# A change to a kernel

A Trainium2 kernel in raw Bass. Each change is traced through the code before it is run; then its result is given, and at the end why.

## The inputs

From the reference program:

~~~python
kernel_name = 'mk_sandwich_d1_jaxref_r8_3e604d'
~~~

The reference program's inputs, by name, type and shape:

~~~text
L0_attn_x: float32 [16, 512, 128]
L0_attn_Wr: float32 [128, 128]
L0_attn_Wk: float32 [128, 128]
L0_attn_Wv: float32 [128, 128]
L0_attn_Wo: float32 [128, 128]
L0_attn_r_mu: float32 [128]
L0_attn_k_mu: float32 [128]
L0_attn_v_mu: float32 [128]
L0_attn_w: float32 [128]
L0_attn_u: float32 [128]
L0_ffn_gate_W: float32 [8, 128]
L0_ffn_w1_e: float32 [8, 128, 512]
L0_ffn_w3_e: float32 [8, 128, 512]
L0_ffn_w2_e: float32 [8, 512, 128]
L0_ffn_w1_s: float32 [8, 128, 64]
L0_ffn_w3_s: float32 [8, 128, 64]
L0_ffn_w2_s: float32 [8, 64, 128]
~~~

## The kernel

This version passes the check below. Parts that the changes do not touch are left out, as marked.

~~~python
from contextlib import ExitStack
import concourse.bass as bass
from concourse import mybir
F32 = mybir.dt.float32
F32R = mybir.dt.float32r
BF16 = mybir.dt.bfloat16
I32 = mybir.dt.int32
ALU = mybir.AluOpType
ACT = mybir.ActivationFunctionType
AX_X = mybir.AxisListType.X
P = 128
EPS = 1e-5
LOWEST = -3.0e38
CONSTS = 21
def wait(eng, sem, value):
    if isinstance(value, int) and value <= 0:
        return
    eng.wait_ge(sem, value)
class Own:
    def __init__(self, eng, sem, per, step, passed=None):
        self.eng, self.sem, self.per, self.base, self.n, self.passed = eng, sem, per, step * per, 0, passed
    def did(self, ins):
        self.n += 1
        ins.then_inc(self.sem, 1)
    def settle(self):
        self.eng.wait_ge(self.sem, self.base + self.n)
        if self.passed is not None:
            self.eng.sem_inc(self.passed, 1)
    def end(self):
        assert self.n == self.per, (self.n, self.per)
def pipeline(eng, count, skew, step, turn=2, new_turn=lambda: None):
    first, last = skew + skew % 2 + 2, count - count % 2
    last -= (last - first) % turn
    for t in range(first):
        step(t, t % turn, t // turn)
    with eng.Fori(0, (last - first) // turn) as i:
        new_turn()
        for n in range(first, first + turn):
            step(turn * i + n, n % turn, i + n // turn)
    new_turn()
    for t in range(last, count + skew):
        step(t, t % turn, t // turn)
def within(t, count):
    return not isinstance(t, int) or 0 <= t < count
def wait_turns(eng, sems, amount, n, at):
    if isinstance(n, int):
        wait(eng, sems[at], amount * (n // len(sems)))
    else:
        eng.wait_ge(sems[at], amount // len(sems) * (n - at))
def build(nc, x_d, Wr_d, Wk_d, Wv_d, Wo_d, rmu_d, kmu_d, vmu_d, w_d, u_d,
          gate_d, w1_d, w3_d, w2_d, w1s_d, w3s_d, w2s_d, out_d):
    NB, T, D = x_d.shape
    E, _, F = w1_d.shape
    NS, _, FS = w1s_d.shape
    J = T // P
    C = F // P
    SEL = 2
    TOK = NB * T
    GROUPS = [(0, 1), (1, 4)] + [(b, b + 4) for b in range(4, NB, 4)]
    SPLITS = 2 * E + 2
# ... lines 61 to 64 left out
    XW = D + 2
# ... lines 66 to 72 left out
    with ExitStack() as ctx:
        def sb(name, shape, dt=F32):
            return ctx.enter_context(nc.sbuf_tensor(name, shape, dt))
        def sem(name):
            return ctx.enter_context(nc.semaphore(name))
        def sem2(name):
            return [sem(name + "_even"), sem(name + "_odd")]
        bank = [ctx.enter_context(nc.psum_tensor(f"bank{n}", [P, 512], F32)) for n in range(8)]
# ... lines 81 to 91 left out
        gateT = sb("gateT", [P, E])
# ... lines 93 to 99 left out
        ident = sb("ident", [P, P])
# ... lines 101 to 109 left out
        xT = sb("xT", [P, 2, T + 2])
# ... lines 111 to 120 left out
        an = sb("an", [P, J, D])
        xf = sb("xf", [P, 2, J, XW])
        xfT = sb("xfT", [P, 2, T])
# ... lines 124 to 127 left out
        st3 = sb("st3", [P, J, 6])
        mv3 = sb("mv3", [P, 2, J, 2])
        veps3, nmean3 = sb("veps3", [P, 2, J]), sb("nmean3", [P, 2, J])
        rstd3, nbias3 = sb("rstd3", [P, 2, J]), sb("nbias3", [P, 2, J])
# ... lines 132 to 134 left out
        rstd2, nbias2 = sb("rstd2", [P, J]), sb("nbias2", [P, J])
        lmax = sb("lmax", [P, J])
        ldiff = sb("ldiff", [P, J, E])
        expl = sb("expl", [P, 2, J * E])
# ... lines 139 to 176 left out
        sg = xT[:, 0, 0:F]
        h = ek
        hT = th
        ys = sb("ys", [P, 2, D])
        yrow = sb("yrow", [P, 4], I32)
        fxT = xfT
        fxTh, fxTl = w13h[:, 0, :, :], w13l[:, 0, :, :]
        fsg = ek
        fh = enk
        y2 = w2[:, 0:4, :, :].rearrange("p (q n) c d -> p q (n c d)", q=2).rearrange("p q (j n) -> p q j n", j=J)
        acc, acc2, fn = xn, ekcnt[:, :, :].rearrange("p q (j d) -> p q j d", d=D), xT[:, 0, 0:J * D].rearrange("p (j d) -> p j d", d=D)
        res = y
        consts, consts0 = sem("consts"), sem("consts0")
# ... lines 190 to 196 stand in the diff
        ln2_stats, ln2_rstd = sem("ln2_stats"), sem("ln2_rstd")
        xn_ready, xT_psum, xT_ready = sem("xn_ready"), sem("xT_psum"), sem("xT_ready")
        rk_psum, v_psum, exps_ready = sem("rk_psum"), sem("v_psum"), sem("exps_ready")
        ekcnt_ready, y_ready, attn_psum, an_ready = sem("ekcnt_ready"), sem("y_ready"), sem("attn_psum"), sem("an_ready")
        xf_ready, xfT_psum, xfT_ready = sem("xf_ready"), sem("xfT_psum"), sem("xfT_ready")
        logits_psum, ldiff_ready, expl_ready = sem("logits_psum"), sem("ldiff_ready"), sem("expl_ready")
        both_ready, rank_psum, idx_ready = sem("both_ready"), sem("rank_psum"), sem("idx_ready")
        pads_ready, table_ready = sem("pads_ready"), sem("table_ready")
        padded, padded_unused = sem("padded"), sem("padded_unused")
        xs_in, ys_out = [sem(f"xs_in{n}") for n in range(4)], sem2("ys_out")
        xsT_psum, xsTh_ready, xsT_ready = sem("xsT_psum"), sem("xsTh_ready"), sem("xsT_ready")
        g_psum, u_psum, silu_ready, h_ready = sem("g_psum"), sem("u_psum"), sem("silu_ready"), sem("h_ready")
        hT_psum, hT_ready, y_psum, ys_ready = sem("hT_psum"), sem("hT_ready"), sem("y_psum"), sem("ys_ready")
        yrow_ready = sem("yrow_ready")
        f_in, y2_in, out_done = sem2("f_in"), sem2("y2_in"), sem2("out_done")
        fxTh_ready, fxT_ready = sem("fxTh_ready"), sem("fxT_ready")
# ... lines 213 to 219 stand in the diff
        ps_xT, ps_xfT, ps_r, ps_k, ps_attn, ps_small = (bank[n] for n in (0, 1, 2, 3, 6, 7))
        ps_v = (bank[4], bank[5])
        ps_logits = ps_small[:, 0:J * E]
        ps_rank = ps_small[:, J * E:2 * J * E]
        ps_total = ps_small[:, 2 * J * E:2 * J * E + E]
        ps_xsT, ps_g, ps_u, ps_hT, ps_y = (bank[n] for n in (0, 1, 2, 3, 4))
        ps_fg, ps_fu, ps_sh = bank[0:2], bank[2:4], bank[4:6]
        def xcols(b):
            v = x_all[:, b, :] if isinstance(b, int) else x_all[:, bass.ds(b, 1), :].rearrange("p a n -> p (a n)")
            return v.rearrange("p (j d) -> p j d", d=D)
        def weight(n):
            half = E // 2
            raw_w = stage[:, n // half % 2, n % half, :]
            if n >= 2 * E:
# ... lines 234 to 242 stand in the diff
        def _(sp):
            for n, wd in enumerate((Wr_d, Wk_d, Wv_d, Wo_d)):
                sp.dma_start(raw[:, n, :], wd).then_inc(w_small, 16)
            sp.dma_start(xcols(0), x_t[0]).then_inc(x_in[0], 16)
            sp.dma_start(gate_raw[:, :], gate_d).then_inc(w_small, 16)
            for n, vd in enumerate((rmu_d, kmu_d, vmu_d)):
                sp.dma_start(mu[:, n:n + 1], vd.rearrange("(d a) -> d a", a=1)).then_inc(w_small, 16)
            sp.dma_start(wvec[:, :], w_d.rearrange("(d a) -> d a", a=1)).then_inc(w_small, 16)
            sp.dma_start(uvec[:, :], u_d.rearrange("(d a) -> d a", a=1)).then_inc(w_small, 16)
            def load_x(g):
                for b in range(*GROUPS[g]):
                    sp.dma_start(xcols(b), x_t[b]).then_inc(x_in[g], 16)
            def load_w13(n):
                wait(sp, lo_ready, E // 2 * (n - 1))
                if n == 4:
                    for k, wd in enumerate((w1s_d, w3s_d)):
                        sp.dma_start(stage[:, n % 2, k, :].rearrange("p (n f) -> p n f", f=FS), wd.rearrange("n d f -> d n f"))\
                          .then_inc(w13_in[n], 16)
                else:
# ... lines 262 to 281 stand in the diff
                sp.dma_start(xs_d[bass.ds(row, P), :], zrow[:, :]).then_inc(padded, 16)
            sp.wait_ge(table_ready, 1)
            for q in range(2):
                sp.wait_ge(scattered[q], NB // 2 * SEL * J * 16)
            sp.wait_ge(padded, E * 16)
            sp.wait_ge(padded_unused, 16)
            def load_slot(k, at, turn):
                if within(k, SLOTS):
                    wait(sp, xsT_psum, k - 3)
                    wait(sp, yrow_ready, k - 3)
                    row = sp.value_load(slot_row[0:1, k:k + 1] if isinstance(k, int) else slot_row[0:1, bass.ds(k, 1)],
                                        min_val=0, max_val=ROWS - P)
                    sp.dma_start(xs[:, at, :], xs_d[bass.ds(row, P), :]).then_inc(xs_in[at], 16)
            pipeline(sp, SLOTS, 4, load_slot, turn=4)
            for q in range(2):
                sp.wait_ge(xfT_out[q], NB // 2 * 16)
            def carry(n, par, half):
                if within(n, NB):
                    wait(sp, fxT_ready, n - 1)
                    sp.dma_start(fxT[:, par, :], xfT_d[n * P:(n + 1) * P, :] if isinstance(n, int)
                                 else xfT_d[bass.ds(n * P, P), :]).then_inc(f_in[par], 16)
                if isinstance(n, int) and n == 1:
                    for q in range(2):
                        sp.wait_ge(ys_out[q], SLOTS // 2 * 16)
                b = n - 1
                if within(b, NB):
                    wait(sp, shared_used, b - 1)
                    src = ys_t[b] if isinstance(b, int) else ys_t[bass.ds(b, 1)].rearrange("a p j d -> p (a j) d")
                    sp.dma_start(y2[:, 1 - par, :, :], src).then_inc(y2_in[1 - par], 16)
                o = n - 4
                if within(o, NB):
                    sp.wait_ge(res_ready, o + 1)
                    dst = out_t[o] if isinstance(o, int) else out_t[bass.ds(o, 1)].rearrange("a p j d -> p (a j) d")
                    sp.dma_start(dst, res[:, par, :].rearrange("p (j d) -> p j d", d=D)).then_inc(out_done[par], 16)
            pipeline(sp, NB, 4, carry)
            for q in range(2):
                sp.wait_ge(out_done[q], NB // 2 * 16)
        @block.gpsimd
        def _(pool):
            g = nc.gpsimd
            g.memset(ident[:, :], 0.0).then_inc(consts0, 1)
# ... lines 323 to 342 left out
            for q in range(2):
                numbers(xf[:, q, :, D], [[2 * P, J]], base=2 * T * (q - 2), per_partition=2)
            pool.wait_ge(consts0, 2)
            const(g.affine_select(out=ident[:, :], in_=ident[:, :], compare_op=ALU.not_equal, fill=1.0, base=0,
# ... lines 347 to 353 left out
            def rsqrt(me, stats_sem, count, ve, nm, rs, nb, done, width):
                pool.wait_ge(stats_sem, count)
                pool.sem_inc(pool_passed, 1)
                me.did(g.tensor_tensor(rs, ve, mhalf[:, 0:width], ALU.pow))
                me.settle()
                g.tensor_tensor(nb, nm, rs, ALU.mult).then_inc(done, 1)
                me.end()
            def rsqrt1(g):
                tiles = slice(GROUPS[g][0] * J, GROUPS[g][1] * J)
                rsqrt(Own(pool, own["pool1"], 1, g, pool_passed), ln1_stats, g + 1,
                      veps1[:, tiles], nmean1[:, tiles], rstd1[:, tiles], nbias1[:, tiles], ln1_rstd,
# ... lines 365 to 399 stand in the diff
                pool.indirect_dma_start(ys_d[:, :], bass.IndirectOffsetOnAxis(ap=yrow[:, at:at + 1], axis=0),
                                        ys[:, at % 2, :], None, bounds_check=SEL * TOK - 1, oob_is_err=False)\
                    .then_inc(ys_out[at % 2], 16)
            pipeline(pool, SLOTS, 0, spread, turn=4)
            def last_norm(b, par, half):
                if within(b, NB):
                    rsqrt(Own(pool, own["poolf"], 1, b, pool_passed), fstats, b + 1,
                          veps2[:, :], nmean2[:, :], rstd2[:, :], nbias2[:, :], frstd, J)
            pipeline(pool, NB, 0, last_norm)
        @block.scalar
        def _(act):
            s = nc.scalar
            act.wait_ge(w_small, 160)
            s.activation(eu[:, :], uvec[:, :], ACT.Exp).then_inc(setup_act, 1)
            act.wait_ge(setup_dve, 2)
            s.activation(decay[:, :], wfull[:, :], ACT.Exp, scale=-1.0).then_inc(setup_act, 1)
            s.activation(grow[:, :], wfull[:, :], ACT.Exp).then_inc(setup_act, 1)
            act.wait_ge(consts, CONSTS)
            def tiles_of(small, b):
                return small[:, b * J:(b + 1) * J] if isinstance(b, int) else small[:, bass.ds(b * J, J)]
            def norm(dst, src, rs, nb):
                for j in range(J):
# ... lines 422 to 438 stand in the diff
                    wait(act, ekcnt_ready, m - 1)
                    s.activation(th[:, par, :], ps_r[:, :], ACT.Tanh, scale=0.5)
                    s.activation(enk[:, par, :], ps_k[:, :], ACT.Exp, scale=-1.0)
# ... lines 442 to 469 stand in the diff
                if within(k - 4, SLOTS):
                    act.wait_ge(yrow_ready, k - 3)
                    wait_turns(act, ys_out, 16, k - 4, par)
                    act.wait_ge(y_psum, k - 3)
                    s.activation(ys[:, par, :], ps_y[:, 0:D], ACT.Copy).then_inc(ys_ready, 1)
                if within(k - 3, SLOTS):
                    wait(act, y_psum, k - 4)
                    act.wait_ge(hT_psum, k - 2)
                    s.activation(hT[:, 1 - par, :], ps_hT[:, :], ACT.Copy).then_inc(hT_ready, 1)
                if within(k - 1, SLOTS):
                    wait(act, h_ready, k - 1)
                    act.wait_ge(g_psum, k)
                    s.activation(sg, ps_g[:, :], ACT.Silu).then_inc(silu_ready, 1)
                if within(k, SLOTS):
                    wait(act, u_psum, k - 1)
                    act.wait_ge(xsT_psum, k + 1)
                    s.activation(xsTh[:, par, :], ps_xsT[:, 0:P], ACT.Copy).then_inc(xsTh_ready, 1)
            pipeline(act, SLOTS, 4, tile)
            act.wait_ge(h_ready, SLOTS)
            act.wait_ge(hT_psum, SLOTS)
            def shared(t, par, half):
                m, r = t - 1, t - 3
                def silu(c):
                    if within(m, NB):
                        act.wait_ge(fgu_psum, C * m + (c + 1))
                        wait(act, fh_ready, C * m + (c - 1))
                        s.activation(fsg[:, c % 2, :], ps_fg[c % 2][:, :], ACT.Silu).then_inc(fsilu, 1)
                def part(js):
                    if within(r, NB):
                        for j in js:
                            last = s.activation(fn[:, j, :], acc2[:, 1 - par, j, :], ACT.Identity,
                                                bias=nbias2[:, j:j + 1], scale=rstd2[:, j:j + 1])
                        return last
                silu(0)
                if within(r, NB):
                    act.wait_ge(frstd, r + 1)
                    wait(act, res_ready, r)
                part(range(0, J // 2))
                silu(1)
                last = part(range(J // 2, J))
                if within(r, NB):
                    last.then_inc(fn_ready, 1)
                silu(2)
                if within(t, NB):
                    act.wait_ge(f_in[par], 16 * half + 16)
                    wait(act, fgu_psum, C * (t - 1))
                    s.activation(fxTh[:, par, :], fxT[:, par, :], ACT.Copy).then_inc(fxTh_ready, 1)
                silu(3)
            pipeline(act, NB, 3, shared)
        @block.tensor
        def _(pe):
            p = nc.tensor
            pe.wait_ge(w_small, 160)
            pe.wait_ge(consts, CONSTS)
            for n in range(4):
                p.transpose(bank[0][:, n * P:(n + 1) * P], raw[:, n, :], ident[:, :])
# ... lines 526 to 532 stand in the diff
                if within(m, NB):
                    pe.wait_ge(xT_ready, m + 1)
                    wait(pe, exps_ready, m)
                    project(0, ps_r)
                    project(1, ps_k).then_inc(rk_psum, 1)
                if within(c, NB):
# ... lines 539 to 545 stand in the diff
                    wait(pe, an_ready, b)
                    for j in range(J):
                        last = p.matmul(ps_attn[:, j * P:(j + 1) * P], y[:, 1 - par, j * P:(j + 1) * P], woT[:, :],
                                        start=True, stop=True)
                    last.then_inc(attn_psum, 1)
                if within(c, NB):
# ... lines 552 to 558 stand in the diff
                    wait(pe, y_ready, m - 1)
                    project(2, ps_v[par]).then_inc(v_psum, 1)
                if within(a, NB):
                    pe.wait_ge(xn_ready, a + 1)
                    wait(pe, xT_ready, a)
                    for j in range(J):
                        last = p.transpose(ps_xT[:, j * P:(j + 1) * P], xn[:, j, :], ident[:, :])
                    last.then_inc(xT_psum, 1)
                if within(c, NB):
                    pe.wait_ge(both_ready, c + 1)
                    p.matmul(ps_rank, upper[:, :], both[:, :], start=True, stop=False)
                    for j in range(1, J):
                        p.matmul(ps_rank[:, j * E:J * E], ones[:, :], both[:, 0:(J - j) * E], start=False, stop=(j == J - 1))
# ... lines 572 to 578 stand in the diff
                p.matmul(dst, lh, rl, start=False, stop=False)
                return p.matmul(dst, lh, rh, start=False, stop=True)
            pe.wait_ge(w_big, 32)
            pe.wait_ge(lo_ready, 2 * E)
            pe.wait_ge(table_ready, 1)
            def expert(k):
                return pe.value_load(slot_ei[0:1, k:k + 1] if isinstance(k, int) else slot_ei[0:1, bass.ds(k, 1)],
                                     min_val=0, max_val=E - 1)
            known = []
            def tile(k, at, turn):
# ... lines 589 to 593 left out
                if within(k - 3, SLOTS):
                    wait(pe, h_ready, k - 2)
                    for c in range(C):
                        last = p.transpose(ps_hT[:, c * P:(c + 1) * P], h[:, q, c * P:(c + 1) * P], ident[:, :])
                    last.then_inc(hT_psum, 1)
                if within(k - 1, SLOTS):
                    if isinstance(k, int) and k == 1:
# ... lines 601 to 604 left out
                if within(k, SLOTS):
                    pe.wait_ge(xs_in[at], 16 * turn + 16)
                    p.transpose(ps_xsT[:, 0:P], xs[:, at, 0:D], ident[:, :]).then_inc(xsT_psum, 1)
                if within(k - 1, SLOTS):
                    up(ps_u, 1).then_inc(u_psum, 1)
                if within(k - 3, SLOTS):
                    e3 = known[-3] if len(known) >= 3 else expert(k - 3)
                    pe.wait_ge(hT_ready, k - 2)
                    for c in range(C):
                        last = p.matmul(ps_y[:, 0:D], hT[:, q, c * P:(c + 1) * P],
                                        w2[:, bass.ds(e3, 1), c, :].rearrange("p a d -> p (a d)"),
                                        start=(c == 0), stop=(c == C - 1))
                    last.then_inc(y_psum, 1)
# ... lines 618 to 620 left out
            def shared(m, par, half):
                def up(c):
                    wait(pe, fh_ready, C * m + (c - 1))
                    x = (fxTh[:, par, :], fxTl[:, par, :])
                    for n, dst in enumerate((ps_fg, ps_fu)):
                        last = split(dst[c % 2][:, :], (sh_h[:, n, c * P:(c + 1) * P], sh_l[:, n, c * P:(c + 1) * P]), x)
                    last.then_inc(fgu_psum, 1)
                def down(b, q, c):
                    pe.wait_ge(fh_ready, C * b + (c + 1))
                    if c == 0:
                        wait(pe, shared_used, b - 1)
                    for j in range(J):
                        last = p.matmul(ps_sh[q][:, j * P:(j + 1) * P], fh[:, c % 2, j * P:(j + 1) * P], w2s[:, c, :],
                                        start=(c == 0 and j == 0), stop=(c == C - 1), skip_group_check=True)
                    last.then_inc(down_done, 1)
# ... lines 636 to 646 left out
        def _(dve):
            v = nc.vector
            stats1 = Own(dve, own["stats1"], NB * J + len(GROUPS), 0)
            def first_stats(g):
                start, stop = GROUPS[g]
                dve.wait_ge(x_in[g], 16 * (stop - start))
                dve.sem_inc(dve_passed, 1)
                for b in range(start, stop):
                    for j in range(J):
                        stats1.did(v.bn_stats(st1[:, (b - start) * J + j, :], xcols(b)[:, j, :]))
                stats1.settle()
                dve.sem_inc(dve_passed, 1)
                for n in range((stop - start) * J):
                    last = v.bn_aggr(mv1[:, start * J + n, :], st1[:, n, :])
                stats1.did(last)
                stats1.settle()
                tiles = slice(start * J, stop * J)
                v.tensor_scalar(veps1[:, tiles], mv1[:, tiles, 1], EPS, None, ALU.add)
                v.tensor_scalar(nmean1[:, tiles], mv1[:, tiles, 0], -1.0, None, ALU.mult).then_inc(ln1_stats, 1)
# ... lines 666 to 670 left out
            v.tensor_scalar(wfull[:, :], wfull[:, :], wvec[:, 0:1], None, ALU.add).then_inc(setup_dve, 1)
            v.tensor_scalar(omu[:, :], mu[:, :], -1.0, 1.0, ALU.mult, ALU.add).then_inc(setup_dve, 1)
            dve.wait_ge(setup_dve, 3)
            dve.wait_ge(turned, 1)
            for n in range(3):
                src = bank[0][:, n * P:(n + 1) * P]
                v.tensor_scalar(mix_w[:, n, 0, :], src, mu[:, n:n + 1], None, ALU.mult).then_inc(setup_dve, 1)
                v.tensor_scalar(mix_w[:, n, 1, :], src, omu[:, n:n + 1], None, ALU.mult).then_inc(setup_dve, 1)
            v.tensor_scalar(woT[:, :], bank[0][:, 3 * P:4 * P], 0.5, None, ALU.mult).then_inc(setup_dve, 1)
            v.tensor_copy(gateT[:, :], bank[1][:, 0:E]).then_inc(setup_dve, 1)
            dve.wait_ge(setup_act, 3)
# ... lines 682 to 695 stand in the diff
                logits = ps_logits.rearrange("p (j e) -> p j e", e=E)
                best = xf[:, cp, :, D + 1]
                def low(n):
                    hi, lo, raw_w = weight(n)
                    dve.wait_ge(hi_ready, n + 1)
                    v.tensor_tensor(lo, raw_w, hi.bitcast(F32), ALU.subtract).then_inc(lo_ready, 1)
                def m_ekv():
                    dve.wait_ge(v_psum, m + 1)
                    mix_next.did(v.tensor_tensor(ekv[:, :], ps_v[par][:, :], ek[:, par, :], ALU.mult))
                def m_bprev():
                    dve.wait_ge(exps_ready, m + 1)
                    mix_next.did(v.tensor_tensor_scan(Bprev[:, 2:T], grow[:, 1:T - 1], enk[:, par, 1:T - 1], 0.0,
                                                      ALU.mult, ALU.add))
                def m_vb():
                    mix.settle()
                    mix.did(v.tensor_tensor(vb[:, :], ekv[:, :], Bprev[:, :], ALU.mult))
                def m_aprev():
                    mix.did(v.tensor_tensor_scan(Aprev[:, 2:T], decay[:, 1:T - 1], ekv[:, 1:T - 1], 0.0,
                                                 ALU.mult, ALU.add))
                def m_cnt():
                    mix.settle()
                    dve.wait_ge(ekcnt_ready, b + 1)
                    mix.did(v.tensor_tensor(vb[:, :], vb[:, :], ekcnt[:, bp, :], ALU.add))
                def m_wkv():
                    mix.settle()
                    mix.did(v.scalar_tensor_tensor(out=vb[:, :], in0=vb[:, :], scalar=eu[:, 0:1], in1=Aprev[:, :],
                                                   op0=ALU.mult, op1=ALU.add))
                def m_y():
                    mix.settle()
                    mix.end()
                    wait(dve, attn_psum, b - 1)
                    v.scalar_tensor_tensor(out=y[:, bp, :], in0=th[:, bp, :], scalar=1.0, in1=vb[:, :],
                                           op0=ALU.add, op1=ALU.mult).then_inc(y_ready, 1)
                def l_stats(j):
                    if j == 0:
                        dve.wait_ge(attn_psum, b + 1)
                        dve.sem_inc(dve_passed, 1)
                    ln2.did(v.bn_stats(st2[:, j, :], ps_attn[:, j * P:(j + 1) * P]))
                def l_aggr():
                    ln2.settle()
                    dve.sem_inc(dve_passed, 1)
                    for j in range(J):
                        last = v.bn_aggr(mv2[:, j, :], st2[:, j, :])
                    ln2.did(last)
                def l_done():
                    ln2.settle()
                    ln2.end()
                    wait(dve, an_ready, b)
                    v.tensor_scalar(veps2[:, :], mv2[:, :, 1], EPS, None, ALU.add)
                    v.tensor_scalar(nmean2[:, :], mv2[:, :, 0], -1.0, None, ALU.mult).then_inc(ln2_stats, 1)
                def r_max():
                    dve.wait_ge(logits_psum, c + 1)
                    route.did(v.tensor_reduce(lmax[:, :], logits, AX_X, ALU.max))
                def r_diff():
                    route.settle()
                    wait(dve, expl_ready, c)
                    v.tensor_tensor(ldiff[:, :, :], logits, over(lmax[:, :]), ALU.subtract).then_inc(ldiff_ready, 1)
# ... lines 753 to 756 left out
                def r_best():
                    route.settle()
                    wait_turns(dve, scattered, SEL * J * 16, c, cp)
# ... lines 760 to 767 left out
                def r_rmax():
                    route.settle()
                    route.did(v.tensor_reduce(rmax[:, :], rest[:, :, :], AX_X, ALU.max))
                def r_cand2():
                    route.settle()
                    route.did(v.tensor_tensor(cand2[:, :, :], rest[:, :, :], over(rmax[:, :]), ALU.is_equal))
                def r_cand3():
                    route.settle()
                    route.did(v.tensor_tensor(cand3[:, :, :], cand2[:, :, :], first[:, :, :], ALU.mult))
                def r_best2():
                    route.settle()
                    route.did(v.tensor_reduce(cbest2[:, :], cand3[:, :, :], AX_X, ALU.max))
                def r_two():
                    route.settle()
                    route.did(v.tensor_tensor(two, cand3[:, :, :], over(cbest2[:, :]), ALU.is_equal))
                def r_both():
                    route.settle()
                    route.end()
                    v.tensor_tensor(both[:, :], chosen[:, 0, :], chosen[:, 1, :], ALU.add).then_inc(both_ready, 1)
                def twice(x):
                    return x.rearrange("p (a n) -> p a n", a=1).to_broadcast([P, SEL, J * E])
                def p_gates():
# ... lines 790 to 792 left out
                    place.did(v.tensor_reduce(zsum[:, :], expl[:, cp, :].rearrange("p (j e) -> p j e", e=E), AX_X, ALU.add))
                    place.did(v.tensor_scalar(xf[:, cp, :, D], xf[:, cp, :, D], float(2 * 2 * T), None, ALU.add))
                def p_sums():
                    place.settle()
                    place.did(v.tensor_reduce(gsum[:, :, :].rearrange("p k j -> p (k j)"), pickedg[:, :, :], AX_X, ALU.add))
                    place.did(v.reciprocal(zinv[:, :], zsum[:, :]))
                def p_rank():
                    dve.wait_ge(rank_psum, c + 1)
                    place.did(v.tensor_tensor(rank[:, :, :], ps_rank.rearrange("p (j e) -> p j e", e=E),
                                              nextrow[:, :].rearrange("p (a e) -> p a e", a=1).to_broadcast([P, J, E]),
                                              ALU.add))
                def p_gates2():
                    place.settle()
                    place.did(v.tensor_tensor(nextrow[:, :], ps_total, nextrow[:, :], ALU.add))
                    eight = slice(c * 8, c * 8 + 8) if isinstance(c, int) else bass.ds(c * 8, 8)
                    place.did(v.scalar_tensor_tensor(
                        out=gates_all[:, eight].rearrange("p (k j) -> p k j", k=SEL), in0=gsum[:, :, :], scalar=0.5,
                        in1=zinv[:, :].rearrange("p (a j) -> p a j", a=1).to_broadcast([P, SEL, J]),
                        op0=ALU.mult, op1=ALU.mult))
                def p_pick():
                    place.did(v.tensor_tensor(picked[:, :, :].rearrange("p (k j) e -> p k (j e)", k=SEL), chosen[:, :, :],
                                              twice(rank[:, :, :].rearrange("p j e -> p (j e)")), ALU.mult))
                def p_rows():
                    place.settle()
                    place.did(v.tensor_reduce(posf[:, :], picked[:, :, :], AX_X, ALU.add))
                    place.settle()
# ... lines 819 to 870 stand in the diff
                dc.settle()
            dve.wait_ge(own["place"], NB * 10)
            v.tensor_copy(nextrow_i[:, :], nextrow[:, :]).then_inc(pads_ready, 1)
            dve.wait_ge(w_big, 32)
            dc.did(v.tensor_scalar(w2s[:, :, :], w2s[:, :, :], 0.5 / NS, None, ALU.mult))
            do(v.tensor_tensor(tcount[:, :], nextrow[:, :], region0[:, :], ALU.subtract))
            do(v.tensor_tensor(tedge[:, :, :],
                               tcount[:, :].rearrange("p (e a) -> p e a", a=1).to_broadcast([P, E, TOK // P]),
                               edge0[:, :].rearrange("p (a n) -> p a n", a=1).to_broadcast([P, E, TOK // P]), ALU.is_gt))
            do(v.tensor_reduce(tnum[:, :], tedge[:, :, :], AX_X, ALU.add))
            dc.did(v.tensor_tensor_scan(tend[:, :], one8[:, :], tnum[:, :], 0.0, ALU.mult, ALU.add))
            do(v.tensor_scalar(tjump[:, :], tnum[:, :], -float(P), float(REGION), ALU.mult, ALU.add))
# ... lines 883 to 885 left out
            dc.did(v.tensor_reduce(slot_n[:, :], past[:, :, :].rearrange("p e n -> p n e"), AX_X, ALU.add))
            do(v.tensor_tensor(pastj[:, :, :], past[:, :, :],
                               tjump[:, :].rearrange("p (e a) -> p e a", a=1).to_broadcast([P, E, SLOTS]), ALU.mult))
            dc.did(v.tensor_reduce(slot_r[:, :], pastj[:, :, :].rearrange("p e n -> p n e"), AX_X, ALU.add))
            do(v.tensor_scalar(slot_e[:, :], slot_n[:, :], float(E - 1), None, ALU.min))
            do(v.tensor_scalar(slot_ne[:, :], slot_e[:, :], -1.0, float(E), ALU.mult, ALU.add))
            dc.end()
            v.tensor_copy(slot_ei[:, :], slot_e[:, :])
            v.scalar_tensor_tensor(out=slot_row[:, :], in0=slotno[:, :], scalar=float(P), in1=slot_r[:, :],
                                   op0=ALU.mult, op1=ALU.add).then_inc(table_ready, 1)
            def tile(k, at, turn):
# ... lines 897 to 901 left out
                if within(k - 1, SLOTS):
                    wait(dve, hT_psum, k - 2)
                    dve.wait_ge(silu_ready, k)
                    dve.wait_ge(u_psum, k)
                    v.tensor_tensor(h[:, 1 - par, :], ps_u[:, :], sg, ALU.mult).then_inc(h_ready, 1)
                if within(k, SLOTS):
# ... lines 908 to 911 left out
                    v.scalar_tensor_tensor(out=yrow[:, at:at + 1], in0=xs[:, at, D + 1:D + 2], scalar=ne,
                                           in1=xs[:, at, D:D + 1], op0=ALU.not_equal, op1=ALU.add).then_inc(yrow_ready, 1)
            pipeline(dve, SLOTS, 4, tile, turn=4)
            dve.wait_ge(ys_ready, SLOTS)
            def combine(t, par, half):
                m, b, r = t - 1, t - 2, t - 3
                acc_own = Own(dve, own["acc"], 3 * J + 1, b)
                has_b = within(b, NB)
# ... lines 920 to 922 left out
                def hidden(c):
                    if within(m, NB):
                        dve.wait_ge(fsilu, C * m + (c + 1))
                        wait(dve, down_done, C * m + (c - 1))
# ... lines 927 to 929 left out
                if has_b:
                    dve.wait_ge(down_done, C * (b + 1))
                    dve.wait_ge(y2_in[par], 8 * (b - par) + 16 if not isinstance(b, int) else 16 * (b // 2) + 16)
# ... lines 933 to 936 left out
                if has_b:
                    acc_own.settle()
                    wait(dve, fn_ready, b - 1)
# ... lines 940 to 943 left out
                if has_b:
                    acc_own.settle()
                    dve.sem_inc(dve_passed, 1)
# ... lines 947 to 958 left out
                if has_b:
                    acc_own.settle()
                    dve.sem_inc(dve_passed, 1)
                    for j in range(J):
                        last = v.bn_aggr(mv2[:, j, :], st2[:, j, :])
# ... lines 964 to 966 left out
                    wait(dve, fn_ready, b)
                    v.tensor_scalar(veps2[:, :], mv2[:, :, 1], EPS, None, ALU.add).then_inc(shared_used, 1)
                    v.tensor_scalar(nmean2[:, :], mv2[:, :, 0], -1.0, None, ALU.mult).then_inc(fstats, 1)
# ... lines 970 to 991 left out
~~~

## The check

Each version is built for the chip and then run in the instruction-level simulator with its race detector on. The run must end, and the outputs must be finite and agree with the reference within bounds. A version can fail by a data race, a semaphore race, a deadlock, NaN or inf, wrong values, a read of memory that it has not written, or a refusal by the build. The simulator fills memory that was never written with NaN and refuses most reads of bytes that still belong to an earlier tile. The race detector takes semaphore waits and drains, with what follows from them, as order. Queue order serves between TensorE's matmuls and transposes, except in the row-tile case below; on another engine it does not order a compute instruction's write after an earlier compute instruction's read, whatever the distance. It also counts as data races, when nothing orders them, two engines on one PSUM bank and 32-partition quadrant, reads included; two matmuls from different row tiles of one tiling mode into one bank and quadrant; and two Pool instructions in which different Q7 cores both read or both write the same 16 partitions, the cores being counted from each operand's start partition. A wait on an engine's compute instruction covers its earlier compute instructions. Most reads of SBUF or PSUM bytes last written under another tensor's name are refused, padding included.

## Change 1, to the kernel above

~~~diff
--- before.py
+++ after.py
@@ -190,7 +190,7 @@
         w_small, w_big = sem("w_small"), sem("w_big")
         turned, setup_act, setup_dve = sem("turned"), sem("setup_act"), sem("setup_dve")
         x_in, w13_in = [sem(f"x_in{n}") for n in range(len(GROUPS))], [sem(f"w13_in{n}") for n in range(5)]
-        xfT_out, scattered = sem2("xfT_out"), sem2("scattered")
+        xfT_out, scattered, residual_done = sem2("xfT_out"), sem2("scattered"), sem("residual_done")
         hi_ready, lo_ready = sem("hi_ready"), sem("lo_ready")
         ln1_stats, ln1_rstd = sem("ln1_stats"), sem("ln1_rstd")
         ln3_stats, ln3_rstd = sem("ln3_stats"), sem("ln3_rstd")
@@ -213,7 +213,7 @@
         fgu_psum, fsilu, fh_ready = sem("fgu_psum"), sem("fsilu"), sem("fh_ready")
         down_done, shared_used = sem("down_done"), sem("shared_used")
         fstats, frstd, fn_ready, res_ready = sem("fstats"), sem("frstd"), sem("fn_ready"), sem("res_ready")
-        own = {k: sem("own_" + k) for k in ("stats1", "ln3", "mix", "ln2", "res", "route", "place", "table", "pool1", "pool3", "pool2",
+        own = {k: sem("own_" + k) for k in ("stats1", "ln3", "mix", "ln2", "route", "place", "table", "pool1", "pool3", "pool2",
                                             "acc", "fln", "poolf")}
         act_passed, pool_passed, dve_passed = sem("act_passed"), sem("pool_passed"), sem("dve_passed")
         block = ctx.enter_context(nc.Block())
@@ -234,9 +234,9 @@
                 return sh_h[:, n - 2 * E, :], sh_l[:, n - 2 * E, :], raw_w
             return w13h[:, n % E, n // E, :], w13l[:, n % E, n // E, :], raw_w
         def first_groups(t):
-            return {0: [1], 1: [2], 3: [3], 4: [4]}.get(t, []) if isinstance(t, int) else []
+            return {0: [1], 1: [2, 3], 2: [4]}.get(t, []) if isinstance(t, int) else []
         def splits(t):
-            return {1: range(0, SPLITS // 2), 2: range(SPLITS // 2, SPLITS)}.get(t, ()) if isinstance(t, int) else ()
+            return {1: range(0, E), 2: range(E, 2 * E), 3: range(2 * E, SPLITS)}.get(t, ()) if isinstance(t, int) else ()
         def group_of(b):
             return sum(b >= end for _, end in GROUPS)
         @block.sync
@@ -262,20 +262,20 @@
                     some = slice(n % 2 * (E // 2), (n % 2 + 1) * (E // 2))
                     sp.dma_start(stage[:, n % 2, :, :], (w3_d if n // 2 else w1_d)[some].rearrange("e d f -> d e f"))\
                       .then_inc(w13_in[n], 16)
-            for load, n in ((load_x, 1), (load_w13, 0), (load_w13, 1), (load_x, 2), (load_x, 3), (load_x, 4),
-                            (load_w13, 2), (load_w13, 3), (load_w13, 4)):
+            for load, n in ((load_x, 1), (load_w13, 0), (load_w13, 1), (load_x, 2), (load_x, 3),
+                            (load_w13, 2), (load_x, 4), (load_w13, 3), (load_w13, 4)):
                 load(n)
             sp.wait_ge(lo_ready, SPLITS)
             sp.dma_start(w2[:, :, :, :], w2_d.rearrange("e (c f) d -> f e c d", f=P)).then_inc(w_big, 16)
             sp.dma_start(w2s[:, :, :], w2s_d.rearrange("n f d -> (n f) d").rearrange("(c f) d -> f c d", f=P))\
               .then_inc(w_big, 16)
             def mix(t, par, half):
-                c = t - 4
+                c = t - 5
                 if within(c, NB):
                     sp.wait_ge(xfT_ready, c + 1)
                     sp.dma_start(xfT_d[c * P:(c + 1) * P, :] if isinstance(c, int) else xfT_d[bass.ds(c * P, P), :],
-                                 xfT[:, par, :]).then_inc(xfT_out[par], 16)
-            pipeline(sp, NB, 4, mix)
+                                 xfT[:, 1 - par, :]).then_inc(xfT_out[1 - par], 16)
+            pipeline(sp, NB, 5, mix)
             sp.wait_ge(pads_ready, 1)
             for e in range(E):
                 row = sp.value_load(nextrow_i[0:1, e:e + 1], min_val=0, max_val=E * REGION - P)
@@ -365,35 +365,33 @@
                       tiles.stop - tiles.start)
             rsqrt1(0)
             def step(t, par, half):
-                m, b, c, d = t - 2, t - 3, t - 4, t - 5
-                q = 1 - par
-                def scatter(k, js, q):
-                    for j in js:
+                m, b, r, c, d = t - 2, t - 3, t - 4, t - 5, t - 6
+                def scatter(k, q):
+                    for j in range(J):
                         pool.indirect_dma_start(
                             xs_d[:, :], bass.IndirectOffsetOnAxis(ap=idx[:, q, k * J + j:k * J + j + 1], axis=0),
                             xf[:, q, j, :], None).then_inc(scattered[q], 16)
+                if within(d, NB):
+                    scatter(1, par)
+                if within(r, NB):
+                    rsqrt(Own(pool, own["pool3"], 1, r, pool_passed), ln3_stats, r + 1,
+                          veps3[:, par, :], nmean3[:, par, :], rstd3[:, par, :], nbias3[:, par, :], ln3_rstd, J)
                 if within(b, NB):
                     rsqrt(Own(pool, own["pool2"], 1, b, pool_passed), ln2_stats, b + 1,
                           veps2[:, :], nmean2[:, :], rstd2[:, :], nbias2[:, :], ln2_rstd, J)
+                for group in first_groups(t):
+                    rsqrt1(group)
                 if within(m, NB):
                     pool.wait_ge(exps_ready, m + 1)
                     pool.sem_inc(pool_passed, 1)
                     wait(pool, y_ready, m - 1)
                     pool.sem_inc(pool_passed, 1)
                     g.tensor_tensor(ekcnt[:, par, :], ek[:, par, :], cnt[:, :], ALU.mult).then_inc(ekcnt_ready, 1)
-                if within(d, NB):
-                    scatter(1, range(1, J), 1 - par)
-                if within(b, NB):
-                    rsqrt(Own(pool, own["pool3"], 1, b, pool_passed), ln3_stats, b + 1,
-                          veps3[:, q, :], nmean3[:, q, :], rstd3[:, q, :], nbias3[:, q, :], ln3_rstd, J)
-                for group in first_groups(t):
-                    rsqrt1(group)
                 if within(c, NB):
                     pool.wait_ge(idx_ready, c + 1)
                     pool.sem_inc(pool_passed, 1)
-                    scatter(0, range(J), par)
-                    scatter(1, range(1), par)
-            pipeline(pool, NB, 5, step)
+                    scatter(0, 1 - par)
+            pipeline(pool, NB, 6, step)
             def spread(k, at, turn):
                 pool.wait_ge(ys_ready, k + 1)
                 pool.sem_inc(pool_passed, 1)
@@ -422,17 +420,13 @@
                     last = s.activation(dst(j), src[:, j, :], ACT.Identity, bias=nb[:, j:j + 1], scale=rs[:, j:j + 1])
                 return last
             def step(t, par, half):
-                a, m, b, c = t - 1, t - 2, t - 3, t - 4
+                a, m, b, r, c = t - 1, t - 2, t - 3, t - 4, t - 5
+                q = 1 - par
                 if within(c, NB):
-                    act.wait_ge(ln3_rstd, c + 1)
-                    wait_turns(act, scattered, SEL * J * 16, c, par)
-                    act.sem_inc(act_passed, 1)
-                    norm(lambda j: xf[:, par, j, 0:D], xcols(c), rstd3[:, par, :], nbias3[:, par, :])\
-                        .then_inc(xf_ready, 1)
+                    wait(act, logits_psum, c - 1)
+                    wait_turns(act, xfT_out, 16, c, q)
                     act.wait_ge(xfT_psum, c + 1)
-                    wait(act, logits_psum, c - 1)
-                    wait_turns(act, xfT_out, 16, c, par)
-                    s.activation(xfT[:, par, :], ps_xfT[:, :], ACT.Copy).then_inc(xfT_ready, 1)
+                    s.activation(xfT[:, q, :], ps_xfT[:, :], ACT.Copy).then_inc(xfT_ready, 1)
                 if within(m, NB):
                     act.wait_ge(rk_psum, m + 1)
                     wait(act, y_ready, m - 1)
@@ -442,28 +436,34 @@
                     s.activation(ek[:, par, :], ps_k[:, :], ACT.Exp).then_inc(exps_ready, 1)
                 if within(c, NB):
                     act.wait_ge(ldiff_ready, c + 1)
-                    s.activation(expl[:, par, :], ldiff[:, :, :].rearrange("p j e -> p (j e)"), ACT.Exp)\
+                    s.activation(expl[:, q, :], ldiff[:, :, :].rearrange("p j e -> p (j e)"), ACT.Exp)\
                      .then_inc(expl_ready, 1)
                 if within(a, NB):
                     act.wait_ge(ln1_rstd, group_of(a) + 1 if isinstance(a, int) else len(GROUPS))
                     wait(act, xT_psum, a)
                     act.sem_inc(act_passed, 1)
                     norm(lambda j: xn[:, j, :], xcols(a), tiles_of(rstd1, a), tiles_of(nbias1, a)).then_inc(xn_ready, 1)
+                    wait(act, v_psum, a - 1)
+                    act.wait_ge(xT_psum, a + 1)
+                    s.activation(xT[:, q, 2:T + 2], ps_xT[:, :], ACT.Copy).then_inc(xT_ready, 1)
+                if within(r, NB):
+                    wait_turns(act, scattered, SEL * J * 16, r, par)
+                    act.wait_ge(ln3_rstd, r + 1)
+                    act.sem_inc(act_passed, 1)
+                    norm(lambda j: xf[:, par, j, 0:D], xcols(r), rstd3[:, par, :], nbias3[:, par, :])\
+                        .then_inc(xf_ready, 1)
                 if within(b, NB):
+                    wait(act, residual_done, b)
                     act.wait_ge(ln2_rstd, b + 1)
                     norm(lambda j: an[:, j, :], ps_attn[:, :].rearrange("p (j d) -> p j d", d=D), rstd2, nbias2)\
                         .then_inc(an_ready, 1)
-                if within(a, NB):
-                    wait(act, v_psum, a - 1)
-                    act.wait_ge(xT_psum, a + 1)
-                    s.activation(xT[:, 1 - par, 2:T + 2], ps_xT[:, :], ACT.Copy).then_inc(xT_ready, 1)
                 for n in splits(t):
                     if n % (E // 2) == 0:
                         act.wait_ge(w13_in[n // (E // 2)], 32 if n == 2 * E else 16)
                         act.sem_inc(act_passed, 1)
                     hi, _, raw_w = weight(n)
                     s.activation(hi, raw_w, ACT.Copy).then_inc(hi_ready, 1)
-            pipeline(act, NB, 4, step)
+            pipeline(act, NB, 5, step)
             act.wait_ge(y_ready, NB)
             act.wait_ge(v_psum, NB)
             def tile(k, par, half):
@@ -526,7 +526,7 @@
             p.transpose(bank[1][:, 0:E], gate_raw[:, :], ident[0:E, 0:E]).then_inc(turned, 1)
             pe.wait_ge(setup_dve, 11)
             def step(t, par, half):
-                a, m, b, c = t - 1, t - 2, t - 3, t - 4
+                a, m, b, c = t - 1, t - 2, t - 3, t - 5
                 def project(n, dst):
                     p.matmul(dst[:, :], mix_w[:, n, 0, :], xT[:, par, 2:T + 2], start=True, stop=False)
                     return p.matmul(dst[:, :], mix_w[:, n, 1, :], xT[:, par, 1:T + 1], start=False, stop=True)
@@ -539,7 +539,7 @@
                     pe.wait_ge(xf_ready, c + 1)
                     wait(pe, xfT_ready, c)
                     for j in range(J):
-                        last = p.transpose(ps_xfT[:, j * P:(j + 1) * P], xf[:, par, j, 0:D], ident[:, :])
+                        last = p.transpose(ps_xfT[:, j * P:(j + 1) * P], xf[:, 1 - par, j, 0:D], ident[:, :])
                     last.then_inc(xfT_psum, 1)
                 if within(b, NB):
                     pe.wait_ge(y_ready, b + 1)
@@ -552,7 +552,7 @@
                     pe.wait_ge(xfT_ready, c + 1)
                     wait(pe, idx_ready, c)
                     for j in range(J):
-                        last = p.matmul(ps_logits[:, j * E:(j + 1) * E], xfT[:, par, j * P:(j + 1) * P], gateT[:, :],
+                        last = p.matmul(ps_logits[:, j * E:(j + 1) * E], xfT[:, 1 - par, j * P:(j + 1) * P], gateT[:, :],
                                         start=True, stop=True)
                     last.then_inc(logits_psum, 1)
                 if within(m, NB):
@@ -572,7 +572,7 @@
                     for j in range(J):
                         last = p.matmul(ps_total, ones[:, :], both[:, j * E:(j + 1) * E], start=(j == 0), stop=(j == J - 1))
                     last.then_inc(rank_psum, 1)
-            pipeline(pe, NB, 4, step)
+            pipeline(pe, NB, 5, step)
             def split(dst, left, right, last_stop=True):
                 (lh, ll), (rh, rl) = left, right
                 p.matmul(dst, ll, rh, start=True, stop=False)
@@ -682,14 +682,15 @@
             def over(small):
                 return small.rearrange("p (j a) -> p j a", a=1).to_broadcast([P, J, E])
             def step(t, par, half):
-                m, b, c, bp, cp = t - 2, t - 3, t - 4, 1 - par, par
-                has_m, has_b, has_c = within(m, NB), within(b, NB), within(c, NB)
-                ln3 = Own(dve, own["ln3"], J + 1, b)
+                m, b, r, c = t - 2, t - 3, t - 4, t - 5
+                bp, rp, cp = 1 - par, par, 1 - par
+                has_m, has_b, has_r, has_c = (within(n, NB) for n in (m, b, r, c))
+                ln3 = Own(dve, own["ln3"], J + 1, r)
                 mix = Own(dve, own["mix"], 6, b)
                 mix.n = 2
                 mix_next = Own(dve, own["mix"], 6, m)
                 ln2 = Own(dve, own["ln2"], J + 1, b)
-                rsd = Own(dve, own["res"], 1, b)
+                rsd = Own(dve, residual_done, 1, r)
                 route = Own(dve, own["route"], 10, c)
                 place = Own(dve, own["place"], 10, c)
                 one, two = (chosen[:, k, :].rearrange("p (j e) -> p j e", e=E) for k in range(SEL))
@@ -819,52 +820,49 @@
                     place.end()
                     v.tensor_copy(idx[:, cp, :], posf[:, :]).then_inc(idx_ready, 1)
                 def residual():
-                    dve.wait_ge(an_ready, b + 1)
-                    rsd.did(v.tensor_tensor(xcols(b), an[:, :, :], xcols(b), ALU.add))
-                def stats_of_b(j):
-                    if j == 0:
-                        rsd.settle()
-                        rsd.end()
-                        dve.sem_inc(dve_passed, 1)
-                    ln3.did(v.bn_stats(st3[:, j, :], xcols(b)[:, j, :]))
+                    dve.wait_ge(an_ready, r + 1)
+                    rsd.did(v.tensor_tensor(xcols(r), an[:, :, :], xcols(r), ALU.add))
+                    rsd.settle()
+                    rsd.end()
+                def third_stats():
+                    dve.sem_inc(dve_passed, 1)
+                    for j in range(J):
+                        ln3.did(v.bn_stats(st3[:, j, :], xcols(r)[:, j, :]))
+                def third_aggr():
+                    ln3.settle()
+                    dve.sem_inc(dve_passed, 1)
+                    wait(dve, xf_ready, r - 1)
+                    dve.sem_inc(dve_passed, 1)
+                    for j in range(J):
+                        last = v.bn_aggr(mv3[:, rp, j, :], st3[:, j, :])
+                    ln3.did(last)
+                    ln3.settle()
+                    ln3.end()
+                    v.tensor_scalar(veps3[:, rp, :], mv3[:, rp, :, 1], EPS, None, ALU.add)
+                    v.tensor_scalar(nmean3[:, rp, :], mv3[:, rp, :, 0], -1.0, None, ALU.mult).then_inc(ln3_stats, 1)
                 def run(has, *parts):
                     if has:
                         for part in parts:
                             part() if callable(part) else part[0](*part[1:])
                 run(has_b, m_vb, m_aprev, m_cnt, m_wkv, m_y)
+                run(has_r, residual, third_stats, third_aggr)
                 for n in splits(t):
                     low(n)
                 for j in range(J):
                     run(has_b, (l_stats, j))
+                run(has_c, r_max)
                 run(has_b, l_aggr)
-                run(has_c, r_max, r_diff)
+                run(has_c, r_diff)
                 run(has_b, l_done)
                 run(has_c, r_cand)
                 run(has_m, m_bprev)
                 run(has_c, r_best, r_one, r_rest)
                 run(has_m, m_ekv)
-                run(has_c, r_rmax, r_cand2, r_cand3, r_best2, r_two)
-                run(has_b, residual)
-                run(has_c, r_both, p_gates)
-                run(has_b, (stats_of_b, 0), (stats_of_b, 1))
-                run(has_c, p_sums)
-                run(has_b, (stats_of_b, 2), (stats_of_b, 3))
-                if has_b:
-                    ln3.settle()
-                    dve.sem_inc(dve_passed, 1)
-                    wait(dve, xf_ready, b - 1)
-                    dve.sem_inc(dve_passed, 1)
-                    for j in range(J):
-                        last = v.bn_aggr(mv3[:, bp, j, :], st3[:, j, :])
-                    ln3.did(last)
-                    ln3.settle()
-                    ln3.end()
-                    v.tensor_scalar(veps3[:, bp, :], mv3[:, bp, :, 1], EPS, None, ALU.add)
-                    v.tensor_scalar(nmean3[:, bp, :], mv3[:, bp, :, 0], -1.0, None, ALU.mult).then_inc(ln3_stats, 1)
+                run(has_c, r_rmax, r_cand2, r_cand3, r_best2, r_two, r_both, p_gates, p_sums, p_rank, p_gates2, p_pick,
+                    p_rows)
                 for g in first_groups(t):
                     first_stats(g)
-                run(has_c, p_rank, p_gates2, p_pick, p_rows)
-            pipeline(dve, NB, 4, step)
+            pipeline(dve, NB, 5, step)
             dc = Own(dve, own["table"], 12, 0)
             def do(ins):
                 dc.did(ins)
~~~

### Trace

1. The diff in order.
- `residual_done` is added and `own["res"]` is dropped, so the semaphore count does not change.
- `first_groups` becomes {0:[1], 1:[2,3], 2:[4]}. `splits` becomes {1: 0..E-1, 2: E..2E-1, 3: 2E..SPLITS-1}.
- SP: the load order moves `load_x(4)` behind `load_w13(2)`. `mix` uses c = t-5, `xfT[:, 1 - par]` and `xfT_out[1 - par]`, with skew 5.
- Pool: r = t-4, c = t-5, d = t-6. Scatter k=1 for d comes first, then rsqrt3(r), rsqrt2(b), rsqrt1, ekcnt(m), scatter k=0 for c. The skew is 6.
- ACT: `xfT[:, q]` for c, exps for m, `expl[:, q]`, xn and xT for a, xf for r, an for b behind `residual_done`, then the splits.
- PE: c = t-5, reading `xf[:, 1 - par]` and `xfT[:, 1 - par]`.
- DVE: residual and third statistics for r = t-4, placed before the `low` calls. `r_max` moves between l_stats and l_aggr, and the interleaving of routing parts with the residual and third statistics is dropped.

2. Constants. `load_x` runs for groups 1 to 4, so GROUPS has five entries and NB = 16. `weight` cuts its stages by E//2, and `load_w13` uses `E // 2 * (n - 1)`. SPLITS = 2E+2, so splits(3) holds exactly two indices, 2E and 2E+1. With skew 5, `first` = 8 and `last` = 16. With skew 6, `first` = 8 also. Steps 0 to 7 are unrolled, so the integer-keyed tables are still reached.

3. Parity. Can c = t-5 pick the wrong half? At t=5 par is 1, c is 0 and 1-par is 0. At t=8 par is 0, c is 3 and 1-par is 1. For d = t-6, `scatter(1, par)` at t=6 has par 0 and d 0. r = t-4 has parity par. All halves agree, and `wait_turns` receives a matching `at`.

4. Reuse of xf. ACT writes `xf[:, par, j, 0:D]` for r after `wait_turns(act, scattered, SEL * J * 16, r, par)`. With J = 4, r=2 waits scattered[0] ≥ 128, which is all eight scatters of batch 0. Pool issues four of them at t=5 and four at the head of t=6, while ACT needs them at t=6. Batch 2 scatters only after idx_ready 3, later than this wait, so no other increments can fill the count. Reuse of `idx` is closed by the same semaphore in `r_best`.

5. Reuse of an. ACT writes an(b) after `wait(act, residual_done, b)`, so residual(b-1) has finished reading. `rsd` has base r and one `did`, and its settle value is r+1. At t=4, an(1) waits for 1, which DVE gives at t=4 once an_ready is 1 from t=3. The order between the two is sound.

6. mv3 and veps3. The write for r follows `wait(dve, xf_ready, r - 1)`, so xf(r-2) is done, and with it the Pool and DVE reads of that half. The Pool write of `rstd3` follows ln3_stats r+1, which inherits this. Closed.

7. Start of the stage loads. `load_w13(2)` waits lo_ready ≥ E/2, and `load_w13(3)` waits lo_ready ≥ E. DVE at t=1 runs low(0..E-1), fed by ACT's splits at t=1 from w13_in[0] and [1], both loaded with no positive wait. At t=1 DVE then takes first_stats(2) and (3), whose loads precede `load_w13(2)`. At t=2 low(E..2E-1) needs w13_in[2] and [3], and both loads are released. At t=2 b = -1, so ACT reaches its splits without the an block. No cycle here.

8. The third split step, t=3. Does ACT reach its splits before DVE needs them? ACT at t=3 has b = 0, and `within(0, 16)` is true. Its order is exps(1), xn(2), xT(2), then
`wait(act, residual_done, b)` (0, skipped), `act.wait_ge(ln2_rstd, b + 1)` (≥ 1), the norm into `an`, and only afterwards `for n in splits(t)`, which yields 2E and 2E+1 and raises `hi_ready` to 2E+1 and 2E+2.

9. DVE at t=3. Its order is `run(has_b, m_vb, m_aprev, m_cnt, m_wkv, m_y)`, no residual since r = -1, then `for n in splits(t): low(n)`. `low(2E)` does `dve.wait_ge(hi_ready, n + 1)`, which is ≥ 2E+1. Only afterwards come l_stats, l_aggr and `l_done`, the last of which increments `ln2_stats`.

10. Who can give ln2_rstd its first count? Only Pool's `rsqrt(Own(pool, own["pool2"], ...), ln2_stats, b + 1, ..., ln2_rstd, J)`, which waits ln2_stats ≥ 1. The only increment of ln2_stats is in `l_done` for b=0, behind low(2E) on DVE. The ring is: DVE waits for hi_ready 2E+1; ACT would give it after an(0); ACT waits for ln2_rstd 1; Pool waits for ln2_stats 1; DVE would give that after low(2E). Can hi_ready already be at 2E+1? Steps 1 and 2 raise it exactly 2E times, and no other printed line increments it. The Trainium skill's overview says each engine has its own instruction stream and program counter, and a wait in that stream stands ahead of the lines behind it. The ring does not open.

11. Does the old code show the same ring? Its splits ran at t=1 and t=2 only, where b is negative and the an block is empty. The new entry at 3 is the first split step with b inside the range.

12. Remaining places, briefly. PSUM bank 7: logits(c) waits idx_ready c, and rank waits both_ready, so DVE reads are ordered. `xfT[:, q]` waits logits_psum c-1 and xfT_out. `mv2` is covered through attn_psum b+1, which follows y_ready b+1. No earlier failure appears at t = 0, 1 or 2.

13. Weighing. The reuse and parity questions close. The ring at t=3 has no dependence on timing, since every wait in it needs a count that lies behind another. It is met before any output. The expected result is that ACT, DVE and Pool stop at t=3, and SP stays at `sp.wait_ge(lo_ready, SPLITS)` with lo_ready at 2E.

Verdict before the run: it deadlocks (chance of passing: 2 in 100).

### Result

The version deadlocked.

~~~text
DeadlockException: Deadlock detected!
simulate(): machine quiescent with 11 timeline(s) still parked — deadlock:
  Core 0: DVE waits for ACT, ACT waits for PL, PL waits for DVE.
  The program has branches, so an instruction said to be still to come may never run.
  Core 0: DVE is stuck at I-4007 (TensorTensor, kernel.py:702): hi_ready (Sem122) is 16 and must be >= 17. ACT I-1254 (Activation, kernel.py:465) would add 1, but comes 5 instructions after I-1248, where ACT is stuck; 1 more instruction would add to it.
  Core 0: ACT is stuck at I-1248 (Activation, kernel.py:420): ln2_rstd (Sem129) is 0 and must be >= 1. PL I-648 (TensorTensor, kernel.py:359) would add 1, but comes 3 instructions after I-644, where PL is stuck; 9 more instructions would add to it.
  Core 0: PL is stuck at I-644 (EventSemaphore, just before kernel.py:357): ln2_stats (Sem128) is 0 and must be >= 1. DVE I-4024 (TensorScalarPtr, kernel.py:746) would add 1, but comes 13 instructions after I-4007, where DVE is stuck; 9 more instructions would ad
~~~

## Trying a fix

Steps 8 to 10 found this ring. DVE's I-4007, the subtract in `low`, reads hi_ready 16 and needs 17; ACT's I-1248 in `norm` needs ln2_rstd 1, Pool's I-644 needs ln2_stats 1. A repair must let ACT issue its t=3 splits before it waits for `ln2_rstd`.

~~~diff
--- before.py
+++ after.py
@@ -453,9 +453,4 @@
                     norm(lambda j: xf[:, par, j, 0:D], xcols(r), rstd3[:, par, :], nbias3[:, par, :])\
                         .then_inc(xf_ready, 1)
-                if within(b, NB):
-                    wait(act, residual_done, b)
-                    act.wait_ge(ln2_rstd, b + 1)
-                    norm(lambda j: an[:, j, :], ps_attn[:, :].rearrange("p (j d) -> p j d", d=D), rstd2, nbias2)\
-                        .then_inc(an_ready, 1)
                 for n in splits(t):
                     if n % (E // 2) == 0:
@@ -464,4 +459,9 @@
                     hi, _, raw_w = weight(n)
                     s.activation(hi, raw_w, ACT.Copy).then_inc(hi_ready, 1)
+                if within(b, NB):
+                    wait(act, residual_done, b)
+                    act.wait_ge(ln2_rstd, b + 1)
+                    norm(lambda j: an[:, j, :], ps_attn[:, :].rearrange("p (j d) -> p j d", d=D), rstd2, nbias2)\
+                        .then_inc(an_ready, 1)
             pipeline(act, NB, 5, step)
             act.wait_ge(y_ready, NB)
~~~

At t=3 the splits now wait only for w13_in[4], whose load needs lo_ready 12, given at t=2. hi_ready then reaches 18 before ACT waits for ln2_rstd, so DVE gets through `low` to `l_done`. At t=1 and t=2 the `an` block is empty, so nothing moves there. No count or buffer changes. The risk left is a race or an alias in left-out lines that the deadlock hid, since the last splits run beside batch 0. Chance of passing: 86 in 100.

The patched version passed the check.

The run confirms that the ring at t=3 is gone, in the check; no chip run was made. The patch cures it by reordering ACT's stream and keeps the whole change. It gives up having an(0) ahead of the last two copies. "A repair must let ACT issue its t=3 splits before it waits for `ln2_rstd`" is too strong: by the printed order, moving the t=3 `low` calls behind `l_done` on DVE would open the ring too (not run).

## Why change 1 failed

An engine meets its waits in program order, so a producer's copy has to stand ahead of any wait whose count comes from behind the consumer's wait for that copy. This rests on the code and on the Trainium skill's architecture overview: every engine has its own instruction stream and program counter. Before the change the splits met only negative b. Its page on debugging hangs names unsatisfiable semaphore waits as a cause, so a chip would hang too (not run).

The trace in hindsight. The trace's verdict was right. Steps 8 to 10 decided it, and step 11 rightly showed why the old entries were free of the ring. The result settles step 10's question whether the count could already be there. Step 13's claim that SP stays at `sp.wait_ge(lo_ready, SPLITS)` is likely, since the printed text names only DVE, ACT and PL. The closures in steps 4 to 6 concern reuse at t=4 and later, which the failing run never reached; the patched version keeps those lines and passed.

To carry over. When per-step side work is moved to a later pipeline step, list which stage blocks become active at that step. Then check that the producing engine reaches the work before any wait that depends on what the consuming engine does after it.
